# A change to a kernel

A Trainium2 kernel in raw Bass. Each change is traced through the code before it is run; then its result is given, and at the end why.

## The inputs

The reference program's inputs, by name, type and shape:

~~~text
L0_attn_a_x: float32 [4, 512, 128]
L0_attn_a_W1: float32 [128, 256]
L0_attn_a_b1: float32 [256]
L0_attn_a_W2: float32 [128, 256]
L0_attn_a_b2: float32 [256]
L0_attn_a_conv_w: float32 [256, 4]
L0_attn_a_conv_b: float32 [256]
L0_attn_a_A_log: float32 [256, 16]
L0_attn_a_x_proj_w: float32 [256, 96]
L0_attn_a_dt_proj_w: float32 [64, 256]
L0_attn_a_dt_proj_b: float32 [256]
L0_attn_a_D_skip: float32 [256]
L0_attn_a_Wo: float32 [256, 128]
L0_attn_a_bo: float32 [128]
L0_attn_b_Wqkv: float32 [384, 128]
L0_attn_b_bqkv: float32 [384]
L0_attn_b_Wd: float32 [128, 128]
L0_attn_b_bd: float32 [128]
L0_ffn_ln1_g: float32 [128]
L0_ffn_ln1_b: float32 [128]
L0_ffn_ln2_g: float32 [128]
L0_ffn_ln2_b: float32 [128]
L0_ffn_wq: float32 [128, 128]
L0_ffn_bq: float32 [128]
L0_ffn_wk: float32 [128, 128]
L0_ffn_bk: float32 [128]
L0_ffn_wv: float32 [128, 128]
L0_ffn_bv: float32 [128]
L0_ffn_wo: float32 [128, 128]
L0_ffn_bo: float32 [128]
L0_ffn_gate_w: float32 [128, 8]
L0_ffn_gate_b: float32 [8]
L0_ffn_w1: float32 [8, 128, 512]
L0_ffn_b1: float32 [8, 512]
L0_ffn_w2: float32 [8, 512, 128]
L0_ffn_b2: float32 [8, 128]
~~~

## The kernel

This version passes the check below. Parts that the changes do not touch are left out, as marked.

~~~python
from contextlib import ExitStack, contextmanager
import numpy as np
import concourse.bass as bass
import concourse.mybir as mybir
F32 = mybir.dt.float32
U32 = mybir.dt.uint32
BF16 = mybir.dt.bfloat16
ALU = mybir.AluOpType
ACT = mybir.ActivationFunctionType
AX = mybir.AxisListType
P = 128
B, S, H = 4, 512, 128
T = B * S
# ... lines 14 to 16 left out
MLP, N_STATE, DT_RANK, CONV_K = 256, 16, 64, 4
HALVES = MLP // P
NH, HD = 16, 8
# ... lines 20 to 28 left out
for _name, _n in (("b1", HALVES), ("b2", HALVES), ("conv_w", HALVES * CONV_K), ("conv_b", HALVES),
# ... lines 30 to 38 left out
def lay_out(inputs):
    g = {k: np.asarray(v) for k, v in inputs.items()}
# ... lines 41 to 57 left out
    cols = {"b1": halves(a("b1")), "b2": halves(a("b2")), "conv_w": halves(a("conv_w")),
            "conv_b": halves(a("conv_b")), "A_log": halves(a("A_log")), "dt_b": halves(a("dt_proj_b")),
# ... lines 60 to 65 left out
    arrays = {
        "in_L0_attn_a_x": g["L0_attn_a_x"],
        "vec": np.concatenate([cols[n] for n in VEC], axis=1),
        "rows": np.broadcast_to(np.concatenate([rows[n] for n in ROW])[None, :], (P, NROW)),
        "m_W1": a("W1"), "m_W2": a("W2"),
        "m_xp": a("x_proj_w")[:, xp_order].reshape(HALVES, P, -1).transpose(1, 0, 2),
        "m_taps": a("conv_w").T.reshape(-1),
        "m_edge": np.concatenate([a("conv_w").T[:CONV_K - 1], np.broadcast_to(a("b1")[None], (CONV_K - 1, MLP)),
                                  -np.triu(np.ones((CONV_K - 1, CONV_K - 1), np.float32), 0)[:, ::-1]], axis=1),
# ... lines 75 to 77 left out
        "f_wall": np.concatenate([f("w1").transpose(1, 0, 2),
                                  f("w2").reshape(E, FT, P, H).transpose(2, 0, 1, 3).reshape(P, E, FT * H),
                                  f("b1").reshape(E, FT, P).transpose(2, 0, 1),
# ... lines 81 to 105 left out
def vec(core, name, k=0, n=1):
    c = VEC[name][0] + k
    return core.vec[:, c:c + n]
# ... lines 109 to 111 left out
def later_loads(core):
    return [n for n in core.w if not n.startswith("m_") and n not in ("ident", "vec")]
def load_phase(core, nc):
    loaded = core.sem("x_and_weights_loaded")
    core.regions_blank = core.sem("regions_blank")
# ... lines 117 to 139 left out
def mamba_phase(core, nc):
    sem, x_sb = core.sem, core.x
    core.regions_blank = nc.alloc_semaphore("regions_blank")
    with ExitStack() as ctx:
# ... lines 144 to 146 left out
        def bank(k, n=1):
            return ps[:, k * S:(k + n) * S]
        def two(k):
            return bank(k, HALVES).rearrange("p (a s) -> p a s", a=HALVES)
        XT, U_IN, G_IN, XP, DT = 0, 1, 3, 5, 6
        DECAY, H_BANK, Y = 0, 4, 6
        AHEAD = 4
        CHUNK = 2
        CHUNKS = N_STATE // CHUNK
        RING = 7
# ... lines 157 to 162 stand in the diff
        du = sb("du", [P, HALVES, T])
        ring = sb("ring", [P, RING, CHUNK, 2, S])
        drive = sb("drive", [P, AHEAD, HALVES * S])
        A = sb("A", [P, HALVES, N_STATE])
        diag_D = sb("diag_D", [P, HALVES, P])
        b1w = sb("b1w", [P, HALVES, CONV_K])
        b1_sum = sb("b1_sum", [P, HALVES])
        u_bias = sb("u_bias", [P, HALVES])
        edge_w = sb("edge_w", [CONV_K - 1, MLP])
        PAD = S + CONV_K - 1
# ... lines 173 to 180 left out
        xnT = [part_of(PAD) for _ in range(2)]
        xp = [part_of(S) for _ in range(2)]
        tap_W = part_of(CONV_K, MLP).rearrange("p (j c) -> p j c", j=CONV_K)
# ... lines 184 to 186 left out
        hC_dve = [part_of(HALVES * S) for _ in range(HC_DVE)]
        hC_pool = [part_of(HALVES * S) for _ in range(H_POOL)]
        h_pool = [part_of(HALVES * S) for _ in range(H_POOL)]
        yg = part_of(HALVES * S).rearrange("p (a s) -> p a s", a=HALVES)
# ... lines 191 to 197 stand in the diff
        s = {n: sem("m_" + n) for n in names.split()}
        x_in = [sem("m_x_in%d" % b) for b in range(B)]
        rows_out = [sem("m_rows_out%d" % b) for b in range(B)]
        ring_in = [sem("m_ring_in%d" % i) for i in range(RING)]
        W1, W2, Wx, Wdt, Wo = (core.w[n] for n in ("m_W1", "m_W2", "m_xp", "m_dt", "m_Wo"))
# ... lines 203 to 206 left out
        f_part = du[:, :, 0:PARTS * S // 2].bitcast(BF16).rearrange("p i (j s) -> p i j s", j=PARTS)
        f_ln = ln[0]
        def tokens(b):
            return slice(b * S, (b + 1) * S)
# ... lines 211 to 219 left out
        with nc.Block() as block:
            @block.sync
            def _(sp):
# ... lines 223 to 234 left out
                def store_rows(b):
                    sp.wait_ge(s["xp_sb"], b + 1)
# ... lines 237 to 266 left out
            def _(pool):
# ... lines 268 to 270 left out
                for b in range(B):
                    tiles = slice(b * TPB, (b + 1) * TPB)
                    pool.wait_ge(s["ln_done"], b + 1)
# ... lines 274 to 276 left out
                def drive_of(step):
# ... lines 278 to 284 left out
                    nc.gpsimd.tensor_tensor(drive[:, step % AHEAD, :].rearrange("p (a s) -> p a s", a=HALVES), du[:, :, tokens(b)],
                                            b_row(step).unsqueeze(1).to_broadcast([P, HALVES, S]),
                                            ALU.mult).then_inc(s["drive_out"], 1)
                def output_of(step):
# ... lines 289 to 292 left out
                    nc.gpsimd.tensor_tensor(hC_pool[i % H_POOL].rearrange("p (a s) -> p a s", a=HALVES),
                                            h_pool[i % H_POOL].rearrange("p (a s) -> p a s", a=HALVES),
                                            c_row(step).unsqueeze(1).to_broadcast([P, HALVES, S]),
                                            ALU.mult).then_inc(s["hC_pool_out"], 1)
# ... lines 297 to 311 left out
            def _(act):
                def load(name, landed):
                    act.dma_start(core.w[name], core.dram[name]).then_inc(s[landed], 16)
                load("m_W1", "taps_in")
                act.dma_start(taps, core.dram["m_taps"].unsqueeze(0).to_broadcast([P, CONV_K * MLP])).then_inc(s["taps_in"], 16)
                load("vec", "taps_in")
                load("m_edge", "taps_in")
                load("m_W2", "w_in")
                load("m_xp", "w_in")
                load("m_dt", "w_in")
                act.wait_ge(s["taps_in"], 64)
                nc.scalar.activation(A[:, :, :], vec(core, "A_log", 0, HALVES * N_STATE).rearrange(
                    "p (a n) -> p a n", a=HALVES), ACT.Exp).then_inc(s["a_exp"], 1)
                act.wait_ge(s["pads_zeroed"], 2)
                def turned(b):
                    act.wait_ge(s["xT_ps"], b + 1)
# ... lines 328 to 338 stand in the diff
                    for k in range(HALVES):
                        last = nc.scalar.activation(gate[:, k, tokens(b)], bank(G_IN + k), ACT.Sigmoid, bias=vec(core, "b2", k))
                    last.then_inc(s["gate_out"], 1)
                def steps(b):
                    act.wait_ge(s["dt_ps"], b + 1)
                    for k in range(HALVES):
                        nc.scalar.activation(du[:, k, tokens(b)], bank(DT + k), ACT.Abs, bias=vec(core, "dt_b", k))
                    for k in range(HALVES):
                        last = nc.scalar.activation(delta[:, k, tokens(b)], bank(DT + k), ACT.Relu, bias=vec(core, "dt_b", k))
                    last.then_inc(s["z_out"], 1)
                def decline(b):
                    act.wait_ge(s["z_out"], b + 1)
                    nc.scalar.activation(du[:, :, tokens(b)], du[:, :, tokens(b)], ACT.Exp, scale=-1.0).then_inc(s["e_out"], 1)
                def logarithm(b):
# ... lines 353 to 387 stand in the diff
                            at = (DECAY + HALVES * (step % 2) + k) * S
                            last = nc.scalar.activation(ps[:, at + 1:at + S], delta[:, k, b * S + 1:(b + 1) * S],
                                                        ACT.Exp, scale=A[:, k, n:n + 1])
                        last.then_inc(s["decay_out"], 1)
                        if (b, n) == (2, 3):
                            act.wait_ge(s["f_hT_ps"], 1)
                            nc.scalar.activation(f_hT, bank(Y + 1), ACT.Identity, bias=vec(core, "ln1_b"),
                                                 scale=vec(core, "ln1_g")).then_inc(s["f_hT_sb"], 1)
                        if (b, n) == (3, 3):
                            for i in range(2):
                                act.wait_ge(s["f_qk_ps"], i + 1)
                                nc.scalar.activation(f_qk[:, i, :], bank(Y + 1), ACT.Identity,
                                                     bias=vec(core, ("bq", "bk")[i])).then_inc(s["f_qk_sb"], 1)
# ... lines 401 to 408 left out
            def _(dve):
                nc.vector.memset(core.minus_half[:, :], -0.5)
                for i in range(2):
                    nc.vector.memset(xnT[i][:, 0:CONV_K - 1], 0.0).then_inc(s["pads_zeroed"], 1)
                def norm(b):
                    dve.wait_ge(x_in[b], 16)
                    if b >= 2:
                        dve.wait_ge(s["xT_ps"], b - 1)
                    layer_norm_stats(nc, dve, None, lambda t: x_sb[:, b * TPB + t, :], TPB, ln[b % 2], s, "ln", b + 1)
                def taps_and_biases():
                    dve.wait_ge(s["taps_in"], 64)
                    nc.vector.tensor_tensor(tap_W, taps.rearrange("p (j c) -> p j c", j=CONV_K),
                                            W1.unsqueeze(1).to_broadcast([P, CONV_K, MLP]), ALU.mult).then_inc(s["tap_W_out"], 1)
                    nc.vector.tensor_tensor(edge_w[:, :], edge[:, 0:MLP], edge[:, MLP:2 * MLP], ALU.mult).then_inc(s["edge_w_out"], 1)
                    for k in range(HALVES):
                        last = nc.vector.tensor_scalar(b1w[:, k, :], vec(core, "conv_w", k * CONV_K, CONV_K),
                                                       vec(core, "b1", k), None, ALU.mult)
# ... lines 426 to 429 left out
                    nc.vector.tensor_tensor(u_bias[:, :], b1_sum[:, :], vec(core, "conv_b", 0, HALVES),
                                            ALU.add).then_inc(s["u_bias_out"], 1)
                    dve.wait_ge(s["ident_in"], 16)
# ... lines 433 to 438 stand in the diff
                        dve.wait_ge(s["dt_ps"], b - 1)
                        dve.wait_ge(rows_out[b - 2], 16)
                    nc.vector.tensor_copy(xp[b % 2][0:ROWS, :], bank(XP)[0:ROWS, :]).then_inc(s["xp_sb"], 1)
                def one_plus(b):
                    dve.wait_ge(s["e_out"], b + 1)
                    nc.vector.tensor_scalar(one_e[b], du[:, :, tokens(b)], 1.0, None, ALU.add).then_inc(s["one_e_out"], 1)
                    dve.wait_ge(s["one_e_out"], b + 1)
                    nc.vector.scalar_tensor_tensor(out=du[:, :, tokens(b)], in0=one_e[b], scalar=-1.0, in1=du[:, :, tokens(b)],
                                                   op0=ALU.add, op1=ALU.subtract).then_inc(s["lost_out"], 1)
                def softplus(b):
                    dve.wait_ge(s["log_out"], b + 1)
                    nc.vector.tensor_tensor(one_e[b], one_e[b], du[:, :, tokens(b)], ALU.subtract).then_inc(s["log1p_out"], 1)
                    dve.wait_ge(s["log1p_out"], b + 1)
                    nc.vector.tensor_tensor(delta[:, :, tokens(b)], delta[:, :, tokens(b)], one_e[b],
                                            ALU.add).then_inc(s["delta_out"], 1)
                    dve.wait_ge(s["delta_out"], b + 1)
                    nc.vector.tensor_tensor(du[:, :, tokens(b)], delta[:, :, tokens(b)], u[:, :, tokens(b)],
                                            ALU.mult).then_inc(s["du_out"], 1)
                norm(0)
                taps_and_biases()
# ... lines 459 to 480 stand in the diff
                    dve.wait_ge(s["decay_out"], step + 1)
                    dve.wait_ge(s["drive_out"], step + 1)
                    if step % N_STATE in ON_POOL:
# ... lines 484 to 491 left out
                    nc.vector.tensor_tensor_scan(h, bank(DECAY + HALVES * (step % 2), HALVES), drive[:, step % AHEAD, :],
                                                 0.0, ALU.mult, ALU.add).then_inc(s["scan_out"], 1)
                def output_of(step):
# ... lines 495 to 498 left out
                    nc.vector.tensor_tensor(hC_dve[i % HC_DVE].rearrange("p (a s) -> p a s", a=HALVES), two(H_BANK),
                                            c_row(step).unsqueeze(1).to_broadcast([P, HALVES, S]),
                                            ALU.mult).then_inc(s["hC_dve_out"], 1)
                def gated(b):
                    dve.wait_ge(s["y_dve"], (b + 1) * len(ON_DVE))
                    dve.wait_ge(s["y_pool"], (b + 1) * len(ON_POOL))
                    nc.vector.tensor_tensor(yg, two(Y), gate[:, :, tokens(b)], ALU.mult).then_inc(s["yg_out"], 1)
# ... lines 506 to 511 left out
                def expert_norm():
# ... lines 513 to 521 left out
                    nc.vector.tensor_scalar(f_ln["var_eps"][:, :], f_ln["mv"][:, :, 1], 1.0 + EPS, EPS * EPS, ALU.mult,
                                            ALU.add).then_inc(s["f_var"], 1)
                def expert_normed():
                    dve.wait_ge(s["f_rstd"], 1)
                    for t in range(TPB):
                        last = nc.vector.tensor_scalar(f_hn[:, t, :], x_sb[:, t, :], f_ln["mv"][:, t, 0:1],
                                                       f_ln["rstd"][:, t:t + 1], ALU.subtract, ALU.mult)
                    last.then_inc(s["f_hn"], 1)
                for step in range(STEPS_ALL):
                    b, n = divmod(step, N_STATE)
                    if n in ON_POOL:
                        continue
# ... lines 534 to 536 left out
                        expert_normed()
                    scan(step)
                    if n == 0 and b > 0:
                        gated(b - 1)
# ... lines 541 to 546 stand in the diff
                add_output(B - 1)
            @block.tensor
            def _(pe):
                def turn(b):
                    pe.wait_ge(s["ln_done"], b + 1)
                    if b >= 1:
                        pe.wait_ge(s["xT_sb"], b)
                    for t in range(TPB):
                        last = nc.tensor.transpose(bank(XT)[:, t * P:(t + 1) * P], xn[b % 2][:, t, :], core.ident[:, :])
# ... lines 556 to 565 stand in the diff
                                                start=False, stop=True)
                    last.then_inc(s["u_ps"], 1)
                def project_gate(b):
                    if b >= 1:
                        pe.wait_ge(s["gate_out"], b)
                    for k in range(HALVES):
                        last = nc.tensor.matmul(bank(G_IN + k), W2[:, k * P:(k + 1) * P], xnT[b % 2][:, CONV_K - 1:],
                                                start=True, stop=True)
                    last.then_inc(s["g_ps"], 1)
                def project_rows(b):
                    pe.wait_ge(s["u_out"], b + 1)
                    if b >= 1:
                        pe.wait_ge(s["xp_sb"], b)
                    for k in range(HALVES):
                        last = nc.tensor.matmul(bank(XP)[0:ROWS, :], Wx[:, k, :], u[:, k, tokens(b)],
                                                start=(k == 0), stop=(k == HALVES - 1))
                    last.then_inc(s["xp_ps"], 1)
                def project_dt(b):
                    pe.wait_ge(s["xp_sb"], b + 1)
                    if b >= 1:
                        pe.wait_ge(s["z_out"], b)
                    for k in range(HALVES):
                        last = nc.tensor.matmul(bank(DT + k), Wdt[:, k * P:(k + 1) * P], xp[b % 2][0:DT_RANK, :],
                                                start=True, stop=True)
# ... lines 590 to 610 stand in the diff
                        pe.wait_ge(s["z_out"], B)
                    else:
                        pe.wait_ge(s["x_out"], b)
                    if b == 2:
# ... lines 615 to 617 left out
                    for k in range(HALVES):
                        nc.tensor.matmul(bank(Y + k), diag_D[:, k, :], u[:, k, tokens(b)], start=True, stop=False)
# ... lines 620 to 660 left out
def layer_norm_stats(nc, dve, pool_rstd, src, tiles, buf, s, pre, i):
    for t in range(tiles):
        last = nc.vector.bn_stats(buf["stats"][:, t, :], src(t))
# ... lines 664 to 667 left out
        last = nc.vector.bn_aggr(buf["mv"][:, t, :], buf["stats"][:, t, :])
# ... lines 669 to 672 left out
    for t in range(tiles):
        last = nc.vector.tensor_scalar(buf["out"][:, t, :], src(t), buf["mv"][:, t, 0:1], buf["rstd"][:, t:t + 1],
                                       ALU.subtract, ALU.mult)
# ... lines 676 to 680 left out
LN_NAMES = ("stats", "mv", "var", "rstd", "done")
PARTS = 3
# ... lines 683 to 686 left out
GROUP = P // HEAD_COLS
GROUPS = NH // GROUP
def split_parts(eng, ops, src, part, rest, s, b):
    done = b * (2 * PARTS - 1)
    for j in range(PARTS):
        eng.sem_inc(s["passed"], 1)
        ops.tensor_copy(part[:, :, j, :], src).then_inc(s["split"], 1)
        eng.wait_ge(s["split"], done + 2 * j + 1)
        if j < PARTS - 1:
            ops.tensor_tensor(rest[j], src, part[:, :, j, :], ALU.subtract).then_inc(s["split"], 1)
            eng.wait_ge(s["split"], done + 2 * j + 2)
# ... lines 698 to 709 left out
QUARTERS = 4
# ... lines 711 to 718 left out
STAGES = 3
V_COLS = HD + 1
V_ROW = NH * V_COLS + HEAD_COLS - V_COLS + 1
def ffn_phase(core, nc, tag, stores=False):
# ... lines 723 to 725 left out
    with ExitStack() as ctx:
# ... lines 727 to 829 left out
        SPLIT_OPS = 2 * PARTS - 1
# ... lines 831 to 870 left out
        def side_free(kind, b, k=0):
            i = side_uses.index((kind, b, k))
# ... lines 873 to 875 left out
        with nc.Block() as block:
            @block.gpsimd
            def _(pool):
                def first_norms(b):
# ... lines 880 to 884 left out
                    for t in range(TPB):
                        last = nc.gpsimd.tensor_scalar(hn[:, t, :], x_sb[:, b * TPB + t, :], mv[:, t, 0:1],
                                                       rstd[:, TPB + t:TPB + t + 1], ALU.subtract, ALU.mult)
# ... lines 888 to 1022 left out
            def _(act):
                def turned(b):
                    act.wait_ge(s["hT_ps"], b + 1)
                    nc.scalar.activation(hnT[:, :], ps[:, SIDE, :], ACT.Identity, bias=vec(core, "ln1_b"),
                                         scale=vec(core, "ln1_g")).then_inc(s["hT_sb"], 1)
                def biased(b, i):
# ... lines 1029 to 1031 left out
                    nc.scalar.activation(qk[:, i, :], ps[:, SIDE, :], ACT.Identity,
                                         bias=vec(core, ("bq", "bk")[i])).then_inc(s["qk_sb"], 1)
# ... lines 1034 to 1052 left out
                def attended(b):
                    act.wait_ge(s["on_ps"], b + 1)
                    nc.scalar.activation(oT[:, :], ps[:, SIDE, :], ACT.Identity, bias=vec(core, "bv")).then_inc(s["on_sb"], 1)
                def turned_again(b):
                    act.wait_ge(s["h2_ps"], b + 1)
                    nc.scalar.activation(h2T[:, :], ps[:, SIDE, :], ACT.Identity, bias=vec(core, "ln2_b"),
                                         scale=vec(core, "ln2_g")).then_inc(s["h2_sb"], 1)
                def rows_turned(j):
# ... lines 1061 to 1063 left out
                    nc.scalar.activation(xsT[:, j % 2, :], ps[:, XT_BANK[j % 2], 0:P], ACT.Identity, bias=vec(core, "ln2_b"),
                                         scale=vec(core, "ln2_g")).then_inc(s["xsT_sb"], 1)
                def raised(j):
# ... lines 1067 to 1070 left out
                    for f in range(FT):
                        c = F + FT * H + f
                        last = nc.scalar.activation(midT[:, j % 2, f, :], ps[:, UP_BANK[j % 2], f * P:(f + 1) * P], ACT.Relu,
                                                    bias=staged[:, j % STAGES, c:c + 1])
# ... lines 1075 to 1125 left out
            def _(dve):
# ... lines 1127 to 1146 left out
                def shift_split(b, k, step):
                    done = SPLIT_OPS * (QUARTERS * b + k)
# ... lines 1149 to 1155 left out
                    elif step == 1:
                        dve.wait_ge(s["m_split"], done + 1)
                        nc.vector.tensor_tensor(max_rest, minus, out[:, 0, :], ALU.subtract).then_inc(s["m_split"], 1)
                    elif step == 2:
                        dve.wait_ge(s["m_split"], done + 2)
                        nc.vector.tensor_copy(out[:, 1, :], max_rest).then_inc(s["m_split"], 1)
                    elif step == 3:
                        dve.wait_ge(s["m_split"], done + 3)
                        nc.vector.tensor_tensor(max_rest, max_rest, out[:, 1, :], ALU.subtract).then_inc(s["m_split"], 1)
                    else:
                        dve.wait_ge(s["m_split"], done + 4)
# ... lines 1167 to 1172 left out
                def divided(b, g):
# ... lines 1174 to 1176 left out
                    nc.vector.tensor_tensor(o_nat[:, :, g * GROUP:(g + 1) * GROUP, :], o_of()[:, :, :, 0:HD],
                                            z_inv[:, :, :].unsqueeze(3).to_broadcast([P, TPB, GROUP, HD]),
                                            ALU.mult).then_inc(s["o_out"], 1)
# ... lines 1180 to 1216 left out
                def ranks(b):
                    dve.wait_ge(s["tie_out"], b + 1)
                    nc.vector.tensor_tensor(lg[:, :, :], lg[:, :, :], down_count, ALU.mult).then_inc(s["rank_out"], 1)
# ... lines 1220 to 1239 left out
                def own_rank(b):
                    dve.wait_ge(s["sum_out"], b + 1)
                    dve.wait_ge(s["hot_out"], b + 1)
                    nc.vector.tensor_tensor(place[:, :, :], place[:, :, :], onehot[:, :, :], ALU.mult).then_inc(s["picked_out"], 1)
# ... lines 1244 to 1250 left out
                def route_early():
# ... lines 1252 to 1262 left out
                    nc.vector.tensor_tensor(starts[:, :, :], before_of, tile_count[:, :].unsqueeze(1).to_broadcast([P, E, E]),
                                            ALU.mult).then_inc(s["route_early"], 1)
# ... lines 1265 to 1274 left out
                    nc.vector.tensor_tensor(jumps[:, 0:EARLY, 1:E], begun[:, 0:EARLY, 1:E],
                                            jump[:, 1:E].unsqueeze(1).to_broadcast([P, EARLY, E - 1]),
                                            ALU.mult).then_inc(s["route_early"], 1)
# ... lines 1278 to 1289 left out
                    nc.vector.tensor_scalar(jump[:, 0:1], taken[:, 0, 0:1], float(P), None, ALU.mult).then_inc(s["route_early"], 1)
                    nc.vector.tensor_scalar(taken[:, 2, 1:E], taken[:, 0, 1:E], float(P), float(CAP), ALU.mult,
                                            ALU.add).then_inc(s["route_early"], 1)
                def route():
# ... lines 1294 to 1304 left out
                    nc.vector.tensor_scalar(jump[:, 1:E], tile_count[:, 0:E - 1], float(-P), None, ALU.mult).then_inc(s["route"], 1)
                    dve.wait_ge(s["route"], 5)
                    nc.vector.tensor_tensor(starts[:, :, :], before_of, taken[:, 1, :].unsqueeze(1).to_broadcast([P, E, E]),
                                            ALU.mult).then_inc(s["route"], 1)
# ... lines 1309 to 1316 left out
                    nc.vector.tensor_tensor(jumps[:, 0:LATE, :], begun[:, 0:LATE, :],
                                            jump[:, :].unsqueeze(1).to_broadcast([P, LATE, E]), ALU.mult).then_inc(s["route"], 1)
# ... lines 1319 to 1412 left out
            def _(pe):
                def turn(bank, src, done):
                    for t in range(TPB):
                        last = nc.tensor.transpose(ps[:, bank, t * P:(t + 1) * P], src(t), core.ident[:, :])
                    last.then_inc(done, 1)
# ... lines 1418 to 1612 left out
def delta_phase(core, nc):
# ... lines 1614 to 1616 left out
    with ExitStack() as ctx:
# ... lines 1618 to 1670 left out
        BLK_STEPS = 2 * BLK - 1
        SPLIT_OPS = 2 * PARTS - 1
        SHIFT_OPS = SPLIT_OPS - 1
# ... lines 1674 to 1826 left out
        with nc.Block() as block:
            @block.gpsimd
            def _(pool):
                def inverse_root(b):
                    pool.wait_ge(s["ln_var"], b + 1)
                    nc.gpsimd.tensor_tensor(rstd[:, :], var_eps[:, :], core.minus_half[:, 0:TPB],
                                            ALU.pow).then_inc(s["ln_rstd"], 1)
                def output_bias(b):
                    tiles = slice(b * TPB, (b + 1) * TPB)
                    pool.wait_ge(s["ln_done"], b + 1)
# ... lines 1837 to 1839 left out
                def inverse_block(n):
                    done = BLK_STEPS * n
                    pool.wait_ge(s["zi_out"], n + 1)
                    pool.wait_ge(s["e_in"], 16 * (n + 1))
                    nc.gpsimd.tensor_tensor(xT_blk[:, :, :], e_blk[:, :, :].rearrange("p i c -> p c i"),
                                            zi_blk[:, :].unsqueeze(1).to_broadcast([P, BLK, BLK]),
                                            ALU.mult).then_inc(s["blk_step"], 1)
                    for j in range(1, BLK - 1):
                        rest_cols = BLK - 1 - j
                        pool.wait_ge(s["blk_step"], done + 2 * j - 1)
                        nc.gpsimd.tensor_tensor(prod[:, 0:j, 0:rest_cols],
                                                xT_blk[:, 0:j, j:j + 1].to_broadcast([P, j, rest_cols]),
                                                xT_blk[:, j:j + 1, j + 1:BLK].to_broadcast([P, j, rest_cols]),
                                                ALU.mult).then_inc(s["blk_step"], 1)
                        pool.wait_ge(s["blk_step"], done + 2 * j)
                        nc.gpsimd.tensor_tensor(xT_blk[:, 0:j, j + 1:BLK], xT_blk[:, 0:j, j + 1:BLK], prod[:, 0:j, 0:rest_cols],
                                                ALU.add).then_inc(s["blk_step"], 1)
                    pool.wait_ge(s["blk_step"], done + 2 * BLK - 3)
                    nc.gpsimd.tensor_tensor(xT_blk[:, :, :], xT_blk[:, :, :], unit_blk[:, :, :], ALU.add).then_inc(s["blk_step"], 1)
                    pool.wait_ge(s["blk_step"], done + 2 * BLK - 2)
                    if n >= 1:
                        pool.wait_ge(s["x_stored"], 16 * n)
                    nc.gpsimd.tensor_tensor(xz_blk[:, :, :], xT_blk[:, :, :],
                                            zi_blk[:, :].unsqueeze(2).to_broadcast([P, BLK, BLK]),
                                            ALU.mult).then_inc(s["blk_step"], 1)
# ... lines 1865 to 1879 left out
            def _(sp):
# ... lines 1881 to 1886 left out
                def first_queries():
                    sp.wait_ge(s["pad_in"], 32)
                    for piece, cols in enumerate(FIRST_COLS[:2]):
                        for i in range(PARTS):
                            sp.dma_start(q_op[i:QK_ROWS:PARTS, :, cols], query_columns(q_scr[0, :, :, :, cols])).then_inc(
# ... lines 1892 to 1963 left out
            def _(act):
                def turned_in(b):
# ... lines 1966 to 1970 left out
                    else:
                        nc.scalar.activation(hT, act_bank("hT", b), ACT.Identity, bias=vec(core, "ln1_b"),
                                             scale=vec(core, "ln1_g")).then_inc(s["act_out"], 1)
                def biased(b, i):
# ... lines 1975 to 1977 left out
                    nc.scalar.activation(qk[:, i, :], act_bank("qk", b, i), ACT.Identity,
                                         bias=vec(core, (("dbq", "dbk") if b < B else ("bq", "bk"))[i])).then_inc(
                                             s["act_out"], 1)
                def split_cast(b, j, i):
                    done = b * SPLIT_OPS
# ... lines 1983 to 1988 left out
                    else:
                        act.wait_ge(split_of(i), done + 2 * j)
                    nc.scalar.copy(part[:, i, j, :], (rest if j else qk)[:, i, :]).then_inc(split_of(i), 1)
                def first_keys():
                    act.wait_ge(s["parts_stored"], 16 * 2 * PARTS)
                    act.wait_ge(s["pad_in"], 32)
                    for piece, cols in enumerate(FIRST_COLS):
                        for i in range(PARTS):
                            act.dma_start(k_op[rows_of_part(i), :, cols], key_rows(k_scr[0, :, :, :, cols])).then_inc(
                                s[f"first_in{piece}"], 16)
                        if piece == 2:
                            for i in range(PARTS):
                                act.dma_start(q_op[i:QK_ROWS:PARTS, :, cols], query_columns(q_scr[0, :, :, :, cols])).then_inc(
# ... lines 2002 to 2007 left out
                def exponential(n, i):
# ... lines 2009 to 2011 left out
                    if i == DIAG_GROUPS and b >= 1:
                        act.wait_ge(s["g_ps"], 2 * later_tiles(n - TPB))
# ... lines 2014 to 2060 left out
                def turned(n, half, k):
                    act.wait_ge(s["an_ps"], 2 * (n * BLKS + k) + half + 1)
                    out = a_all[:, n % TPB, :] if k == TURNS else a_nat[:, :]
                    nc.scalar.copy(own_cols(out, half), turned_cols(half)).then_inc(s["an_sb"], 1)
# ... lines 2065 to 2079 left out
            def _(dve):
# ... lines 2081 to 2089 left out
                def norm_stats(b):
                    for t in range(TPB):
                        last = nc.vector.bn_stats(stats[:, t, :], x_sb[:, b % B * TPB + t, :])
                    last.then_inc(s["ln_stats"], 1)
                def norm_moments(b):
                    dve.wait_ge(s["ln_stats"], b + 1)
                    for t in range(TPB):
                        last = nc.vector.bn_aggr(mv[:, t, :], stats[:, t, :])
                    last.then_inc(s["ln_mv"], 1)
                def norm_variance(b):
                    dve.wait_ge(s["ln_mv"], b + 1)
                    if b < B:
                        nc.vector.tensor_scalar(var_eps[:, :], mv[:, :, 1], EPS, None, ALU.add).then_inc(s["ln_var"], 1)
                    else:
                        nc.vector.tensor_scalar(var_eps[:, :], mv[:, :, 1], 1.0 + EPS, EPS * EPS, ALU.mult,
                                                ALU.add).then_inc(s["ln_var"], 1)
                def normed(b):
                    dve.wait_ge(s["ln_rstd"], b + 1)
# ... lines 2108 to 2112 left out
                    last.then_inc(s["ln_done"], 1)
# ... lines 2114 to 2122 left out
                def times_cos(b, i):
                    dve.wait_ge(s["swapped"], 2 * b + i + 1)
                    nc.vector.tensor_tensor(qk[:, i, :], qk[:, i, :], w["cos"], ALU.mult).then_inc(s["rot1"], 1)
                def times_sin(b, i):
                    dve.wait_ge(s["swapped"], 2 * b + i + 1)
                    nc.vector.tensor_tensor(swap[:, i, :], swap[:, i, :], w["sin"], ALU.mult).then_inc(s["rot2"], 1)
# ... lines 2129 to 2132 left out
                def own_products(b):
                    dve.wait_ge(s["rot3"], 2 * b + 2)
                    nc.vector.tensor_tensor(swap[:, 0, :], qk[:, 0, :], qk[:, 1, :], ALU.mult).then_inc(s["prod_out"], 1)
                def split_rest(b, j, i):
                    done = b * SPLIT_OPS
                    dve.wait_ge(split_of(i), done + 2 * j + 1)
# ... lines 2139 to 2144 left out
                def maximum(n, g):
                    heads, cols = heads_at_once(n), (n % TPB + 1) * P
# ... lines 2147 to 2156 left out
                def shift_split(n):
                    done = SHIFT_OPS * n
# ... lines 2159 to 2161 left out
                    turned = dve_bank("turned_maxima", n)[0:NH, 0:P]
                    nc.vector.tensor_copy(max_part[:, 0, :], turned).then_inc(s["m_split"], 1)
                    dve.wait_ge(s["m_split"], done + 1)
                    nc.vector.tensor_tensor(max_rest[:, :], turned, max_part[:, 0, :], ALU.subtract).then_inc(s["dve_out"], 1)
                def shift_rest(n):
                    done = SHIFT_OPS * n
# ... lines 2168 to 2189 left out
                def off_sum(n):
                    dve.wait_ge(s["z_out"], n + 1)
                    dve.wait_ge(s["dve_ps"], in_dve("turned_sums", n))
                    turned = dve_bank("turned_sums", n)[:, 0:P].rearrange("p (h c) -> p h c", h=GROUP)[:, :, 0:GROUPS]
# ... lines 2194 to 2317 left out
            def _(pe):
# ... lines 2319 to 2352 left out
                def for_maximum(n, g):
                    b, t = bt(n)
                    heads, cols = heads_at_once(n), (t + 1) * P
# ... lines 2356 to 2492 left out
                    earlier_tiles(n, half, step_bank(half), range(t - 1, t)).then_inc(s["g_ps"], 1)
# ... lines 2494 to 2501 left out
                def turned(n, half, k):
                    pe.wait_ge(s["at_sb"], 2 * (n * BLKS + k) + half + 1)
                    if n >= 1 and k == 0:
                        pe.wait_ge(s["an_sb"], 2 * BLKS * n - 1 + half)
                    turn_half(half, aT[:, n % 2], s["an_ps"])
# ... lines 2507 to 2550 left out
    core.sem = allocate
    yield
    core.sem = nc.alloc_semaphore
    nc.clear_and_free_semaphores(handles)
    nc.all_engine_barrier()
def build(nc, arrays, layers=(0, 1, 2, 3)):
    core = Core()
    with ExitStack() as ctx:
        core.sem = nc.alloc_semaphore
        core.dram = {}
        for name, a in arrays.items():
            core.dram[name] = nc.dram_tensor(name, a.shape, mybir.dt.from_np(a.dtype), kind="ExternalInput").ap()
        core.out = nc.dram_tensor("out_0", [B, S, H], F32, kind="ExternalOutput").ap()
        def keep(name, shape, dt=F32):
            return ctx.enter_context(nc.sbuf_tensor(name, shape, dt))
        core.x = keep("x", [P, TILES, H])[:, :, :]
        core.minus_half = keep("minus_half", [P, 2 * TPB])[:, :]
        core.w = {}
        mamba_weights = ExitStack()
        later = ("in_L0_attn_a_x", "ones", "pad", "f_wall", "blank", "m_taps")
# ... lines 2571 to 2574 left out
        core.vec, core.rows, core.ident = core.w["vec"], core.w["rows"], core.w["ident"]
        core.q_scr = nc.dram_tensor("q_scr", [B + 1, PARTS, HD, NH, S], BF16, kind="Internal").ap()
        core.k_scr = nc.dram_tensor("k_scr", [B + 1, HD, PARTS, NH, S], BF16, kind="Internal").ap()
        core.rows_scr = {tag: nc.dram_tensor(tag + "rows_scr", [REGION_ROWS, ROW_COLS], F32, kind="Internal").ap()
                         for tag in ("f1_", "f3_")}
        core.y_scr = nc.dram_tensor("y_scr", [T + REGION_ROWS, H], F32, kind="Internal").ap()
        core.m_scr = nc.dram_tensor("m_scr", [B, PARTS, NH * TPB, P], BF16, kind="Internal").ap()
        core.md_scr = nc.dram_tensor("md_scr", [TILES, PARTS, NH, P], BF16, kind="Internal").ap()
        core.e_scr = nc.dram_tensor("e_scr", [TILES, BLKS, NH, BLK, BLK], F32, kind="Internal").ap()
        core.x_scr = nc.dram_tensor("x_scr", [TILES, BLKS, NH, BLK, BLK], F32, kind="Internal").ap()
        core.z_scr = nc.dram_tensor("z_scr", [TILES, BLKS, NH, BLK], F32, kind="Internal").ap()
        core.bc_scr = nc.dram_tensor("bc_scr", [B, 2 * N_STATE, S], F32, kind="Internal").ap()
# ... lines 2587 to 2611 left out
~~~

## The check

Each version is built for the chip and then run in the instruction-level simulator with its race detector on. The run must end, and the outputs must be finite and agree with the reference within bounds. A version can fail by a data race, a semaphore race, a deadlock, NaN or inf, wrong values, a read of memory that it has not written, or a refusal by the build. The simulator fills memory that was never written with NaN and refuses most reads of bytes that still belong to an earlier tile. The race detector takes semaphore waits and drains, with what follows from them, as order. Queue order serves between TensorE's matmuls and transposes, except in the row-tile case below; on another engine it does not order a compute instruction's write after an earlier compute instruction's read, whatever the distance. It also counts as data races, when nothing orders them, two engines on one PSUM bank and 32-partition quadrant, reads included; two matmuls from different row tiles of one tiling mode into one bank and quadrant; and two Pool instructions in which different Q7 cores both read or both write the same 16 partitions, the cores being counted from each operand's start partition. A wait on an engine's compute instruction covers its earlier compute instructions. Most reads of SBUF or PSUM bytes last written under another tensor's name are refused, padding included.

## Change 1, to the kernel above

~~~diff
--- before.py
+++ after.py
@@ -157,6 +157,10 @@
         HC_DVE, H_POOL = 3, 2
         ROWS = DT_RANK + 2 * N_STATE
         STEPS_ALL = B * N_STATE
+        ON_VECTOR = (0, 2)
+        CONV_STEPS = CONV_K * HALVES
+        DEFERRED = (2, 3)
+        DEFERRED_AT = 1
         gate = sb("gate", [P, HALVES, T])
         u = sb("u", [P, HALVES, T])
         delta = sb("delta", [P, HALVES, T])
@@ -191,7 +195,7 @@
         ln = [{"stats": sb("stats%d" % i, [P, TPB, 6]), "mv": sb("mv%d" % i, [P, TPB, 2]), "var_eps": sb("var%d" % i, [P, TPB]),
                "rstd": sb("rstd%d" % i, [P, TPB]), "out": xn[i]} for i in range(2)]
         names = ("ident_in taps_in w_in rest_in passed pads_zeroed edge_w_out tap_W_out b1w_out b1_sum_out u_bias_out diag_out "
-                 "a_exp a_ready ln_stats ln_mv ln_var ln_rstd ln_done xT_ps xT_sb u_ps u_out g_ps gate_out xp_ps xp_sb "
+                 "a_exp a_ready ln_stats ln_mv ln_var ln_rstd ln_done xT_ps xT_sb raw_out conv_step u_ps u_out g_ps gate_out xp_ps xp_sb "
                  "dt_ps z_out e_out one_e_out lost_out log_out log1p_out delta_out du_out decay_zeroed decay_out drive_out "
                  "scan_out hC_dve_out hC_pool_out y_dve y_pool yg_out o_ps bias_out x_out "
                  "f_stats f_mv f_var f_rstd f_hn f_hT_ps f_hT_sb f_qk_ps f_qk_sb f_split f_stored")
@@ -328,11 +332,22 @@
                     if b >= 2:
                         act.wait_ge(s["g_ps"], b - 1)
                     nc.scalar.copy(xnT[b % 2][:, CONV_K - 1:], bank(XT)).then_inc(s["xT_sb"], 1)
+                def raw(b):
+                    act.wait_ge(s["u_ps"], b + 1)
+                    for k in range(HALVES):
+                        last = nc.scalar.activation(du[:, k, tokens(b)], bank(U_IN + k), ACT.Identity, bias=vec(core, "b1", k))
+                    last.then_inc(s["raw_out"], 1)
                 def inputs(b):
-                    act.wait_ge(s["u_ps"], b + 1)
-                    act.wait_ge(s["u_bias_out"], 1)
-                    for k in range(HALVES):
-                        last = nc.scalar.activation(u[:, k, tokens(b)], bank(U_IN + k), ACT.Sigmoid, bias=u_bias[:, k:k + 1])
+                    if b in ON_VECTOR:
+                        act.wait_ge(s["conv_step"], (ON_VECTOR.index(b) + 1) * CONV_STEPS)
+                        for k in range(HALVES):
+                            last = nc.scalar.activation(u[:, k, tokens(b)], u[:, k, tokens(b)], ACT.Sigmoid,
+                                                        bias=vec(core, "conv_b", k))
+                    else:
+                        act.wait_ge(s["u_ps"], b + 1)
+                        act.wait_ge(s["u_bias_out"], 1)
+                        for k in range(HALVES):
+                            last = nc.scalar.activation(u[:, k, tokens(b)], bank(U_IN + k), ACT.Sigmoid, bias=u_bias[:, k:k + 1])
                     last.then_inc(s["u_out"], 1)
                 def gates(b):
                     act.wait_ge(s["g_ps"], b + 1)
@@ -353,35 +368,38 @@
                     act.wait_ge(s["lost_out"], b + 1)
                     nc.scalar.activation(one_e[b], one_e[b], ACT.Ln).then_inc(s["log_out"], 1)
                 turned(0)
+                raw(0)
+                gates(0)
+                turned(1)
                 inputs(0)
-                turned(1)
-                gates(0)
                 inputs(1)
                 turned(2)
+                raw(2)
                 gates(1)
+                turned(3)
                 steps(0)
                 decline(0)
                 logarithm(0)
                 inputs(2)
-                turned(3)
+                inputs(3)
+                steps(1)
                 gates(2)
-                steps(1)
+                gates(3)
                 decline(1)
+                steps(2)
                 logarithm(1)
-                inputs(3)
-                gates(3)
-                steps(2)
+                steps(3)
                 decline(2)
-                steps(3)
                 decline(3)
-                logarithm(2)
-                logarithm(3)
                 act.wait_ge(s["a_ready"], 1)
                 act.wait_ge(s["decay_zeroed"], 1)
                 for b in range(B):
                     act.wait_ge(s["delta_out"], b + 1)
                     for n in range(N_STATE):
                         step = b * N_STATE + n
+                        if step == DEFERRED_AT + 1:
+                            for later in DEFERRED:
+                                logarithm(later)
                         if step >= 2:
                             act.wait_ge(s["scan_out"], step - 1)
                         for k in range(HALVES):
@@ -433,6 +451,20 @@
                     for k in range(HALVES):
                         last = nc.vector.tensor_scalar(diag_D[:, k, :], core.ident[:, :], vec(core, "D", k), None, ALU.mult)
                     last.then_inc(s["diag_out"], 1)
+                def convolve(b):
+                    done = ON_VECTOR.index(b) * CONV_STEPS
+                    dve.wait_ge(s["raw_out"], ON_VECTOR.index(b) + 1)
+                    for back in range(CONV_K):
+                        for k in range(HALVES):
+                            tap = vec(core, "conv_w", k * CONV_K + CONV_K - 1 - back)
+                            if back == 0:
+                                nc.vector.tensor_scalar(u[:, k, tokens(b)], du[:, k, tokens(b)], tap, None,
+                                                        ALU.mult).then_inc(s["conv_step"], 1)
+                            else:
+                                dve.wait_ge(s["conv_step"], done + (back - 1) * HALVES + k + 1)
+                                held = u[:, k, b * S + back:(b + 1) * S]
+                                nc.vector.scalar_tensor_tensor(out=held, in0=du[:, k, b * S:(b + 1) * S - back], scalar=tap, in1=held,
+                                                               op0=ALU.mult, op1=ALU.add).then_inc(s["conv_step"], 1)
                 def projections(b):
                     dve.wait_ge(s["xp_ps"], b + 1)
                     if b >= 2:
@@ -459,22 +491,22 @@
                 dve.wait_ge(s["a_exp"], 1)
                 nc.vector.tensor_scalar(A[:, :, :], A[:, :, :], -1.0, None, ALU.mult).then_inc(s["a_ready"], 1)
                 norm(1)
+                convolve(0)
                 norm(2)
                 projections(0)
                 norm(3)
+                convolve(2)
+                projections(1)
                 one_plus(0)
-                projections(1)
                 softplus(0)
+                projections(2)
                 one_plus(1)
-                projections(2)
+                projections(3)
                 softplus(1)
-                projections(3)
                 dve.wait_ge(s["gate_out"], B)
                 nc.vector.memset(ps[:, 0:2 * HALVES * S].rearrange("p (a s) -> p a s", s=S)[:, :, 0:1], 0.0).then_inc(s["decay_zeroed"], 1)
-                one_plus(2)
-                one_plus(3)
-                softplus(2)
-                softplus(3)
+                for later in DEFERRED:
+                    one_plus(later)
                 dve.wait_ge(rows_out[B - 2], 16)
                 dve.wait_ge(rows_out[B - 1], 16)
                 def scan(step):
@@ -541,6 +573,9 @@
                     if n + 1 in ON_POOL:
                         scan(step + 1)
                     output_of(step)
+                    if step + 1 == DEFERRED_AT:
+                        for later in DEFERRED:
+                            softplus(later)
                     if n == 2 and b > 0:
                         add_output(b - 1)
                 gated(B - 1)
@@ -556,10 +591,15 @@
                     last.then_inc(s["xT_ps"], 1)
                 def project_u(b):
                     pe.wait_ge(s["xT_sb"], b + 1)
-                    if b >= 1:
+                    if b - 1 in ON_VECTOR:
+                        pe.wait_ge(s["raw_out"], ON_VECTOR.index(b - 1) + 1)
+                    elif b >= 1:
                         pe.wait_ge(s["u_out"], b)
                     for k in range(HALVES):
                         cols = slice(k * P, (k + 1) * P)
+                        if b in ON_VECTOR:
+                            last = nc.tensor.matmul(bank(U_IN + k), W1[:, cols], xnT[b % 2][:, CONV_K - 1:], start=True, stop=True)
+                            continue
                         for j in range(CONV_K):
                             nc.tensor.matmul(bank(U_IN + k), tap_W[:, j, cols], xnT[b % 2][:, j:j + S], start=(j == 0), stop=False)
                         last = nc.tensor.matmul(bank(U_IN + k)[:, 0:CONV_K - 1], edge_w[:, cols], edge[:, 2 * MLP:],
@@ -590,21 +630,29 @@
                     last.then_inc(s["dt_ps"], 1)
                 pe.wait_ge(s["ident_in"], 16)
                 turn(0)
+                pe.wait_ge(s["taps_in"], 64)
+                project_u(0)
+                pe.wait_ge(s["w_in"], 48)
+                project_gate(0)
+                turn(1)
                 pe.wait_ge(s["tap_W_out"], 1)
                 pe.wait_ge(s["edge_w_out"], 1)
-                project_u(0)
-                turn(1)
-                pe.wait_ge(s["w_in"], 48)
-                project_gate(0)
-                for b in range(1, B):
-                    project_u(b)
-                    if b + 1 < B:
-                        turn(b + 1)
-                    project_rows(b - 1)
-                    project_gate(b)
-                    project_dt(b - 1)
-                project_rows(B - 1)
-                project_dt(B - 1)
+                project_u(1)
+                project_rows(0)
+                turn(2)
+                project_u(2)
+                project_gate(1)
+                project_dt(0)
+                turn(3)
+                project_rows(1)
+                project_u(3)
+                project_dt(1)
+                project_gate(2)
+                project_rows(2)
+                project_gate(3)
+                project_dt(2)
+                project_rows(3)
+                project_dt(3)
                 def skip_term(b):
                     if b == 0:
                         pe.wait_ge(s["diag_out"], 1)
~~~

### Trace

1. Hunks in order.
- Constants `ON_VECTOR=(0,2)`, `CONV_STEPS=8`, `DEFERRED=(2,3)`, `DEFERRED_AT=1`.
- Semaphores `raw_out` and `conv_step` are added.
- ACT gains `raw(b)`, from banks 1 and 2 into `du`. `inputs(b)` works in place on `u` for batches 0 and 2. The prologue is reordered, and `logarithm(2)`, `logarithm(3)` move inside the decay loop.
- DVE gains `convolve(b)`, with a new prologue order. `softplus(2)`, `softplus(3)` move after `output_of(0)`.
- PE: `project_u` is one plain matmul per half for batches 0 and 2, with a new bank wait. The PE prologue is written out by hand.

2. Arithmetic of the convolution. `raw` gives x·W1+b1 for all 512 tokens of a batch. At `back=0`, tap 3 multiplies the same token. At `back=3`, tap 0 multiplies token s-3 into `u[b*S+3:(b+1)*S]`, length 509, and the input `du[b*S:(b+1)*S-3]` also has length 509. Tokens before the batch start contribute nothing, b1 included. That is what the edge matmul with the negative triangular matrix arranges on the other path. The index `k*CONV_K+...` is the one `b1w` uses. `conv_b` then enters as the Sigmoid bias, matching `u_bias` = b1_sum + conv_b. Values agree.

3. Same-engine order inside `convolve`. Batch 0, back=1, k=0 waits `conv_step` 0+0+0+1=1, the increment of (0,0); k=1 waits 2. Last, back=3, k=1: wait 2*2+1+1=6, the increment of (2,1), and it increments to 8. Batch 2 starts at done=8; its middle trip back=2, k=0 waits 8+2+1=11, and its last value is 16. Each read of `u` waits on its writer. `inputs(0)` waits 8 and `inputs(2)` waits 16. Only DVE increments, so no threshold can be met by a different increment.

4. Legality. `scalar_tensor_tensor` has two SBUF inputs, both starting at partition 0, and an SBUF `[P,1]` scalar at partition 0. The Vector page of the Trainium skill warns of a hang only when two inputs start in different quadrants; that does not arise. The output coincides exactly with `in1`, not shifted. The plain matmul is 512 fp32 columns, one bank, with `start=True, stop=True`.

5. Do later writers of `du` overtake `convolve`? `steps(0)` writes `du` after ACT has passed `conv_step>=8` in `inputs(0)`; `steps(2)` comes after `inputs(2)` waited 16. The raw write and the later ACT write are joined through `raw_out`, the DVE and `conv_step`. Ordered.

6. PSUM banks 1 and 2. `project_u(1)` waits `raw_out` 1, `project_u(2)` waits `u_out` 2, `project_u(3)` waits `raw_out` 2 (index of 2 is 1, plus 1). Each covers ACT's last read of the preceding batch. For b=0, `b-1=-1` is not in the tuple and `b>=1` is false. Bank 0: `turn(3)` waits `xT_sb` 3. Banks 3 and 4: `project_gate(3)` waits `gate_out` 3. The DVE memset waits `gate_out` 4, after `turned(3)` and `inputs(3)` on ACT, so every reader of banks 0 to 3 is covered.

7. `xnT` reuse. `turned(2)` overwrites slot 0 after `g_ps>=1`; PE issued `project_u(0)` before `project_gate(0)`. `turned(3)` waits `g_ps>=2`, and `project_gate(1)` follows `project_u(1)`. The pages on TensorE state that matmuls complete in program order, so both readers are done. `W1` and `edge` are covered by `taps_in` 64, `tap_W` by its own wait before `project_u(1)`. The DVE's `xn[0]` rewrite in `norm(2)` waits `xT_ps` 1.

8. Deadlock, first part. PE runs turn 0, u0, g0, turn 1 (`ln_done` 2). ACT runs turned 0, raw 0, gates 0, turned 1. DVE's `convolve(0)` meets `raw_out` 1, freeing `inputs(0)`. u1 frees `inputs(1)`; rows 0 frees `projections(0)`. `norm(2)` frees turn 2, turned 2, then u2 (`u_out` 2), raw 2, g1, gates 1. dt0 needs `xp_sb` 1, which arrives. `norm(3)` frees turn 3, turned 3, steps 0 and decline 0.

9. Second part. `logarithm(0)` needs `lost_out` 1; DVE first needs `raw_out` 2 and `xp_ps` 2. PE supplies the latter through rows 1, placed right after turn 3 and waiting only `u_out` 2 and `xp_sb` 1. Then inputs 2, inputs 3 (u3 needs `raw_out` 2), steps 1 (dt1 needs `xp_sb` 2, `z_out` 1). g2, rows 2, g3 follow; gates 2 and 3 pass. `projections(2)` gives `xp_sb` 3 for dt2 and steps 2, and precedes `one_plus(1)`, which frees `logarithm(1)`. Rows 3, `projections(3)`, dt3, steps 3 follow; `softplus(1)` gets `log_out` 2. No cycle.

10. Deferred part. ACT issues decay 0 and 1, waiting inside the loop only `delta_out` 1 (before the loop `a_ready` 1 and `decay_zeroed` 1), then logs 2 and 3, having `lost_out` 4 from `one_plus(3)` before `scan(0)`. DVE runs scan 0, perhaps scan 1 for Pool (`decay_out` 2 already supplied), output 0, then softplus 2 with `log_out` 3 and softplus 3 with 4. ACT's step 2 comes after both logs and waits `scan_out` 1. A hidden Pool wait above `du_out` 2 before the first drive would close a cycle; lines 278 to 284 are left out. On the printed lines, steps of batch 2 first meet `delta_out` 3 at step 32.

11. Do `one_e[2]`, `one_e[3]` share bytes with `hC_dve[0]`, `h_pool`, `drive` or `ring`, which now may be written while they are live? The placement of `one_e` is left out (184 to 186 or 203 to 206). Likewise `taps` is a view whose place is left out, and `raw(0)` now writes `du` early. Neither can be decided from the printed lines.

12. `f_part` covers the first 768 tokens of `du`, batches 0 and 1 only, so deferral of 2 and 3 does not meet it. `skip_term(0)` still waits `z_out` 4 before reusing banks 6 and 7, and `u` of every batch precedes that in ACT order.

13. Weighing: no printed fault in counts, banks, values or order. The residual risk is unseen aliasing of `one_e` and an unseen Pool wait. The riskiest new access in print is `steps(b)` overwriting `du` after `convolve(b)` read it, closed by `act.wait_ge(s["conv_step"], (ON_VECTOR.index(b) + 1) * CONV_STEPS)`. The forecast is a pass.

Verdict before the run: it passes the check (chance of passing: 77 in 100).

### Result

The version passed the check. It also gave the right result on a Trainium2 chip.

## Why change 1 passed

A near version deadlocked:

~~~text
DeadlockException: Deadlock detected!
simulate(): machine quiescent with 40 timeline(s) still parked — deadlock:
  Core 0: PL is stuck at I-316 (EventSemaphore, just before kernel.py:289): m_du_out (Sem138) is 2 and must be >= 3. Everything found on this core that adds to it has run; DVE I-886 (TensorTensor, kernel.py:487) is the last in program order.
  Core 0: ACT is stuck at I-622 (EventSemaphore, just before kerne
~~~

From that version to this one:

~~~diff
--- before.py
+++ after.py
@@ -574,5 +574,5 @@
                         scan(step + 1)
                     output_of(step)
-                    if step == DEFERRED_AT:
+                    if step + 1 == DEFERRED_AT:
                         for later in DEFERRED:
                             softplus(later)
~~~

The riskiest move is deferring `softplus(2)` and `softplus(3)` into the scan loop, because that loop does not visit every step: `if n in ON_POOL: continue`. What keeps it right is `if step + 1 == DEFERRED_AT:`. With `DEFERRED_AT = 1` it fires on trip 0, after `output_of(0)`. By then ACT has issued decays 0 and 1 and goes on to the two logarithms, so `log_out` reaches 4. A scan of step 1 issued in trip 0 needs from ACT only `decay_out` 2, which comes before the logarithms, and from Pool `drive_out` 2, so on the printed lines no cycle forms.

The near version tested `if step == DEFERRED_AT:`, which needs trip 1. Its message says Pool waits for `m_du_out` to be at least 3, that it is 2, and that everything found that adds to it has run. Each `softplus` adds one, so only batches 0 and 1 were emitted. The waits were not caught in a circle; the producer for batch 2 was missing. That fits step 1 being in `ON_POOL`, whose value is not printed: trip 1 is skipped, and its scan runs from trip 0 through `if n + 1 in ON_POOL: scan(step + 1)`. The deciding rule, that a skipped trip emits nothing, comes from the code; the message confirms the missing increment.

The trace in hindsight. The forecast was right. Step 10 decided it: `softplus` 2 and 3 follow output 0, ACT's logarithms precede decay 2, and decays 0 and 1 are enough for the scans before them. It did not ask whether the trip that tests `DEFERRED_AT` is reached past the `continue`, which is the risk the near version shows. Its "perhaps scan 1 for Pool" rested on the unprinted `ON_POOL`.

Recounted: 6, 8, 11 and 16 for `conv_step`, length 509, 768 tokens, and `delta_out` 3 at step 32.

The pass settles for the checker the doubts left open in steps 10 and 11: a hidden Pool wait before the first drive, and sharing of bytes by `one_e` and `taps`. The correct chip result agrees.

To carry over. When work is moved into a Python-unrolled loop under a step test, check that the chosen trip is not skipped by an earlier `continue`, and count the emitted increments against the highest wait on that semaphore.
